# A change to a kernel

A Trainium2 kernel in Tile. Each change is traced through the code before it is run; then its result is given, and at the end why.

## The reference

~~~python
import numpy as np
import jax
import jax.numpy as jnp
def _softmax(x, axis=-1):
    return jax.nn.softmax(x, axis=axis)
def _gelu(x):
    return jax.nn.gelu(x, approximate=True)
def _silu(x):
    return jax.nn.silu(x)
def _sigmoid(x):
    return jax.nn.sigmoid(x)
def _layernorm(x, axis=-1, eps=1e-05):
    m = jnp.mean(x, axis=axis, keepdims=True)
    v = jnp.var(x, axis=axis, keepdims=True)
    return (x - m) / jnp.sqrt(v + eps)
def _scatter_add(tgt, idx, src, axis=0):
    return tgt.at[idx].add(src)
def _segment_sum(src, seg, n):
    return jax.ops.segment_sum(src, seg, n)
kernel_name = 'mk_sandwich_d1_jaxref_r2_a9e720'
def setup_inputs(seed: int=0):
    np.random.seed(seed)
    _w = jnp.asarray
    def _L0_attn_setup():
        import jax, jax.numpy as jnp
        import numpy as np
        H = 16
        W = 128
        NEG = -1000000000.0
        key = jax.random.key(seed)
        k1, k2 = jax.random.split(key)
        x = jax.random.normal(k1, (4, 2048, 512), dtype=jnp.float32)
        w_qkv = jax.random.normal(k2, (512, 1536), dtype=jnp.float32) * 0.02
        return {'x': x, 'w_qkv': w_qkv}
    _L0_attn_in = _L0_attn_setup()
    def _L0_ffn_setup():
        import jax, jax.numpy as jnp
        import numpy as np
        B, S, H, F, E = (8, 1024, 512, 2048, 8)
        INIT_LAMBDA = 0.2
        key = jax.random.key(seed)
        ks = jax.random.split(key, 12)
        std = 0.02
        return {'hidden_states': jax.random.normal(ks[0], (B, S, H), jnp.float32), 'gate_w1': jax.random.normal(ks[1], (H, H), jnp.float32) * 0.01, 'gate_b1': jnp.zeros((H,), jnp.float32), 'gate_w2': jax.random.normal(ks[2], (E, H), jnp.float32) * 0.01, 'gate_b2': jnp.full((E,), INIT_LAMBDA, jnp.float32), 'W1': jax.random.normal(ks[3], (F, H), jnp.float32) * std, 'b1': jax.random.normal(ks[4], (F,), jnp.float32) * std, 'W2': jax.random.normal(ks[5], (H, F), jnp.float32) * std, 'b2': jax.random.normal(ks[6], (H,), jnp.float32) * std, 'TW1': jax.random.normal(ks[7], (E, F, H), jnp.float32) * std, 'Tb1': jax.random.normal(ks[8], (E, F), jnp.float32) * std, 'TW2': jax.random.normal(ks[9], (E, H, F), jnp.float32) * std, 'Tb2': jax.random.normal(ks[10], (E, H), jnp.float32) * std}
    _L0_ffn_in = _L0_ffn_setup()
    _d = {'L0_attn_x': _L0_attn_in['x'], 'L0_attn_w_qkv': _L0_attn_in['w_qkv'], 'L0_ffn_gate_w1': _L0_ffn_in['gate_w1'], 'L0_ffn_gate_b1': _L0_ffn_in['gate_b1'], 'L0_ffn_gate_w2': _L0_ffn_in['gate_w2'], 'L0_ffn_gate_b2': _L0_ffn_in['gate_b2'], 'L0_ffn_W1': _L0_ffn_in['W1'], 'L0_ffn_b1': _L0_ffn_in['b1'], 'L0_ffn_W2': _L0_ffn_in['W2'], 'L0_ffn_b2': _L0_ffn_in['b2'], 'L0_ffn_TW1': _L0_ffn_in['TW1'], 'L0_ffn_Tb1': _L0_ffn_in['Tb1'], 'L0_ffn_TW2': _L0_ffn_in['TW2'], 'L0_ffn_Tb2': _L0_ffn_in['Tb2']}
    _x0 = _d['L0_attn_x']
    _d['L0_attn_x'] = jax.random.normal(jax.random.fold_in(jax.random.key(seed), 1), (4, 2048, 512), dtype=_x0.dtype)
    del _x0
    return _d
def reference(L0_attn_x, L0_attn_w_qkv, L0_ffn_gate_w1, L0_ffn_gate_b1, L0_ffn_gate_w2, L0_ffn_gate_b2, L0_ffn_W1, L0_ffn_b1, L0_ffn_W2, L0_ffn_b2, L0_ffn_TW1, L0_ffn_Tb1, L0_ffn_TW2, L0_ffn_Tb2):
    def _L0_attn_ref(x, w_qkv):
        import jax, jax.numpy as jnp
        import numpy as np
        H = 16
        W = 128
        NEG = -1000000000.0
        B, L, D = x.shape
        E = D // H
        nw = L // W
        qkv = x @ w_qkv
        q, k, v = jnp.split(qkv, 3, axis=-1)
        def to_win(t):
            return t.reshape(B, L, H, E).transpose(0, 2, 1, 3).reshape(B, H, nw, W, E)
        q, k, v = map(to_win, (q, k, v))
        pad = lambda t: jnp.pad(t, ((0, 0), (0, 0), (1, 1), (0, 0), (0, 0)))
        kp, vp = (pad(k), pad(v))
        k_ctx = jnp.concatenate([kp[:, :, i:i + nw] for i in range(3)], axis=3)
        v_ctx = jnp.concatenate([vp[:, :, i:i + nw] for i in range(3)], axis=3)
        scale = E ** (-0.5)
        scores = jnp.einsum('bhnqe,bhnke->bhnqk', q * scale, k_ctx)
        key_pos = (jnp.arange(nw)[:, None] - 1) * W + jnp.arange(3 * W)[None, :]
        valid = (key_pos >= 0) & (key_pos < L)
        scores = jnp.where(valid[None, None, :, None, :], scores, NEG)
        attn = jax.nn.softmax(scores, axis=-1)
        out = jnp.einsum('bhnqk,bhnke->bhnqe', attn, v_ctx)
        return out.reshape(B, H, L, E).transpose(0, 2, 1, 3).reshape(B, L, D)
    def _L0_ffn_ref(hidden_states, gate_w1, gate_b1, gate_w2, gate_b2, W1, b1, W2, b2, TW1, Tb1, TW2, Tb2):
        import jax, jax.numpy as jnp
        import numpy as np
        B, S, H, F, E = (8, 1024, 512, 2048, 8)
        INIT_LAMBDA = 0.2
        x = hidden_states
        h = jax.nn.relu(jnp.einsum('bsh,oh->bso', x, gate_w1) + gate_b1)
        g = jnp.einsum('bso,eo->bse', h, gate_w2) + gate_b2
        g = g.mean(axis=1)
        mW1 = W1 + jnp.einsum('be,efh->bfh', g, TW1)
        mb1 = b1 + g @ Tb1
        mW2 = W2 + jnp.einsum('be,ehf->bhf', g, TW2)
        mb2 = b2 + g @ Tb2
        u = jax.nn.gelu(jnp.einsum('bsh,bfh->bsf', x, mW1) + mb1[:, None, :])
        out = jnp.einsum('bsf,bhf->bsh', u, mW2) + mb2[:, None, :]
        return out
    x = L0_attn_x
    x = x + _layernorm(_L0_attn_ref(_layernorm(x, axis=-1), L0_attn_w_qkv), axis=-1)
    x = x + _layernorm(_L0_ffn_ref(_layernorm(x, axis=-1), L0_ffn_gate_w1, L0_ffn_gate_b1, L0_ffn_gate_w2, L0_ffn_gate_b2, L0_ffn_W1, L0_ffn_b1, L0_ffn_W2, L0_ffn_b2, L0_ffn_TW1, L0_ffn_Tb1, L0_ffn_TW2, L0_ffn_Tb2), axis=-1)
    return x
_drawn_inputs = setup_inputs
def setup_inputs(seed=0):
    import zlib
    import numpy as np
    out = dict(_drawn_inputs(seed))
    spreads = {'L0_ffn_gate_b1': (0.0, 0.737), 'L0_ffn_gate_b2': (0.20000000298023224, 0.2)}
    factors = {'L0_ffn_gate_w1': 3.548, 'L0_ffn_Tb1': 4.153, 'L0_ffn_Tb2': 2.72}
    for name, (base, spread) in spreads.items():
        noise = np.random.default_rng([zlib.crc32(name.encode()), seed]).standard_normal(out[name].shape)
        drawn = base * np.exp(spread * noise) if base else spread * noise
        out[name] = jnp.asarray(drawn.astype(out[name].dtype))
    for name, factor in factors.items():
        out[name] = (out[name] * factor).astype(out[name].dtype)
    return out
~~~

## The kernel

This version passes the check below.

~~~python
from contextlib import ExitStack
import concourse.bass as bass
import concourse.tile as tile
from concourse import mybir
from concourse.bass import ts
from concourse.masks import make_identity
from concourse._compat import with_exitstack
F32 = mybir.dt.float32
AF = mybir.ActivationFunctionType
ALU = mybir.AluOpType
AX = mybir.AxisListType
PSUM = bass.MemoryType.PSUM
DRAM = bass.MemoryType.DRAM
P = 128
NB, L, D = 4, 2048, 512
H, E = 16, 32
W = 128
NW = L // W
KC = D // P
TB = 512
WB = TB // W
NBLK = L // TB
FF = 2048
NX = 8
FC = FF // P
HX = NX // 2
EPS = 1e-5
QSCALE = float(E) ** -0.5
@with_exitstack
def sandwich(ctx: ExitStack, tc: tile.TileContext, x, w_qkv, gw1, gb1, gw2, gb2, w1, b1, w2, b2, tw1, tb1, tw2, tb2, out):
    nc = tc.nc
    ctx.enter_context(tc.manual_schedule())
    const = ctx.enter_context(tc.tile_pool(name="const", bufs=1))
    small = ctx.enter_context(tc.tile_pool(name="small", bufs=4))
    mix = ctx.enter_context(tc.tile_pool(name="mix", bufs=2))
    wp = ctx.enter_context(tc.tile_pool(name="wp", bufs=1))
    dram = ctx.enter_context(tc.tile_pool(name="dram", bufs=1, space=DRAM))
    NBK = NB * NBLK
    NWA = NB * NW
    NS = NWA * KC
    HC = FC // 2
    Q = D // 2
    ident = const.tile([P, P], F32, name="ident")
    ones = const.tile([1, P], F32, name="ones")
    mhalf = const.tile([P, 1], F32, name="mhalf")
    g_all = [const.tile([P, NX], F32, name=f"g{b}") for b in range(NB)]
    mb1_all = [const.tile([P, FC], F32, name=f"mb1_{b}") for b in range(NB)]
    gw1_sb = const.tile([P, KC, D], F32, name="gw1_sb")
    gw2_sb = const.tile([P, KC, NX], F32, name="gw2_sb")
    gb1_sb = const.tile([P, KC], F32, name="gb1_sb")
    gb2_row = const.tile([P, NX], F32, name="gb2_row")
    gb2_col = const.tile([NX, 1], F32, name="gb2_col")
    b1_sb = const.tile([P, FC], F32, name="b1_sb")
    tb1_sb = const.tile([P, NX, FC], F32, name="tb1_sb")
    b2_sb = const.tile([1, D], F32, name="b2_sb")
    tb2_sb = const.tile([NX, D], F32, name="tb2_sb")
    x1_d = {W_: dram.tile([P, D], F32, name=f"x1d_{W_}") for W_ in range(NWA)}
    xT_d = {K: dram.tile([P, KC, TB], F32, name=f"xTd_{K}") for K in range(NBK)}
    m1_d = {
        (b, c, i): dram.tile([P, 2, n, Q], F32, name=f"m1d_{b}_{c}_{i}")
        for b in range(NB)
        for c in range(0, HC, 2)
        for i, n in enumerate((4, 3))
    }
    m2_d = {b: dram.tile([P, 7, HC, Q], F32, name=f"m2d_{b}") for b in range(NB)}
    mb2_d = {b: dram.tile([P, D], F32, name=f"mb2d_{b}") for b in range(NB)}
    A11, A12, S1, S2, S4, S3, A22 = range(7)
    def stats(src, tag):
        st = small.tile([P, 6], F32, tag="st", name=f"st_{tag}")
        nc.vector.bn_stats(st, src)
        mv = small.tile([P, 2], F32, tag="mv", name=f"mv_{tag}")
        nc.vector.bn_aggr(mv, st)
        ve = small.tile([P, 1], F32, tag="ve", name=f"ve_{tag}")
        nc.gpsimd.tensor_scalar(ve, mv[:, 1:2], EPS, None, ALU.add)
        rs = small.tile([P, 1], F32, tag="rs", name=f"rs_{tag}")
        nc.gpsimd.tensor_tensor(rs, ve, mhalf, ALU.pow)
        return mv, rs
    def normalize(dst, src, sm):
        mv, rs = sm
        nc.vector.tensor_scalar(dst, src, mv[:, 0:1], rs, ALU.subtract, ALU.mult)
    def mixer():
        todo = [(b, s, c, e) for b in range(NB) for s in range(2) for c in range(HC) for e in range(NX)]
        ets, accs = {}, {}
        late = []
        def halves(t):
            return t.rearrange("(h c) p d -> c p h d", h=2)
        def load(n):
            b, s, c, e = todo[n]
            base, exps = ((w1, tw1), (w2, tw2))[s]
            if e == 0:
                acc = mix.tile([P, 2, D], F32, tag="acc", name=f"acc_{b}_{s}_{c}")
                nc.sync.dma_start(acc, halves(base)[c])
                accs[b, s, c] = acc
            et = mix.tile([P, 2, D], F32, tag="exps", bufs=4, name=f"exps_{b}_{s}_{c}_{e}")
            nc.sync.dma_start(et, halves(exps[e])[c])
            ets[n] = et
        def store(b, s, c, acc, sums):
            rows = acc.rearrange("p h (q d) -> p h q d", d=Q)
            if s == 0:
                early, later = (m1_d[b, c - c % 2, i][:, c % 2] for i in range(2))
                nc.sync.dma_start(early[:, A11 : A12 + 1, :], rows[:, 0])
                nc.sync.dma_start(early[:, S1 : S2 + 1, :], sums[:, 0:2, :])
                nc.sync.dma_start(later[:, S4 - 4, :], sums[:, 2, :])
                nc.sync.dma_start(later[:, S3 - 4 : A22 - 3, :], rows[:, 1])
            else:
                nc.sync.dma_start(m2_d[b][:, A11 : A12 + 1, c, :], rows[:, :, 0, :])
                nc.sync.dma_start(m2_d[b][:, S1 : S4 + 1, c, :], sums)
                nc.sync.dma_start(m2_d[b][:, S3 : A22 + 1, c, :], rows[:, :, 1, :])
        for n in range(3):
            load(n)
        for n, (b, s, c, e) in enumerate(todo):
            if n + 3 < len(todo):
                load(n + 3)
            for f in late:
                f()
            late = []
            acc = accs[b, s, c]
            nc.vector.scalar_tensor_tensor(acc, ets.pop(n), g_all[b][:, e : e + 1], acc, ALU.mult, ALU.add)
            yield
            if e == NX - 1:
                del accs[b, s, c]
                q = [[acc[:, h, j * Q : (j + 1) * Q] for j in range(2)] for h in range(2)]
                a11, a12, a21, a22 = (q[i][j] if s == 0 else q[j][i] for i in range(2) for j in range(2))
                sums = mix.tile([P, 3, Q], F32, tag="sums", bufs=1, name=f"sums_{b}_{s}_{c}")
                nc.vector.tensor_tensor(sums[:, 0, :], a21, a22, ALU.add)
                nc.vector.tensor_tensor(a21, a11, a21, ALU.subtract)
                nc.vector.tensor_tensor(sums[:, 1, :], sums[:, 0, :], a11, ALU.subtract)
                nc.vector.tensor_tensor(sums[:, 2, :], a12, sums[:, 1, :], ALU.subtract)
                late.append(lambda b=b, s=s, c=c, acc=acc, sums=sums: store(b, s, c, acc, sums))
                yield
        for f in late:
            f()
    def gate_matmuls(pm, xT, oc, kcs=range(KC)):
        for kc in kcs:
            nc.tensor.matmul(pm, lhsT=gw1_sb[:, kc, ts(oc, P)], rhs=xT[:, kc, :], start=(kc == 0), stop=(kc == KC - 1))
    def gate_sum(pm, K, oc, hsum, spare):
        hr = spare(f"hr_{K}_{oc}")
        k = K % NBLK
        nc.scalar.activation(hr, pm, AF.Relu, bias=gb1_sb[:, oc : oc + 1], accum_out=hsum[:, oc, k : k + 1])
    def gate_half(pm, xT, ocs, kcs):
        for n, oc in enumerate(ocs):
            for kc in kcs[n]:
                nc.tensor.matmul(
                    pm[:, n * Q : (n + 1) * Q],
                    lhsT=gw1_sb[:, kc, ts(oc, P)],
                    rhs=xT[:, kc, :],
                    start=(n == kc == 0),
                    stop=True,
                    skip_group_check=True,
                )
    def gate_half_sum(pm, ocs, col, spare):
        hr = spare(f"hrl_{ocs[0]}_{col}")
        for n, oc in enumerate(ocs):
            part = slice(n * Q, (n + 1) * Q)
            nc.scalar.activation(
                hr[:, part],
                pm[:, part],
                AF.Relu,
                bias=gb1_sb[:, oc : oc + 1],
                accum_out=hsum_of[NB - 1][:, oc, col : col + 1],
            )
    def gate_end(b, hsum, spare, bank):
        hm = small.tile([P, KC], F32, tag="hm", name=f"hm_{b}")
        gc = small.tile([NX, 1], F32, tag="gc", name=f"gc_{b}")
        hbs = []
        gcb = small.tile([NX, P], F32, tag="gcb", bufs=1, name=f"gcb_{b}")
        def means():
            nc.vector.tensor_reduce(hm, hsum, AX.X, ALU.add)
            nc.vector.tensor_scalar(hm, hm, 1.0 / L, None, ALU.mult)
            hb = spare(f"hb_{b}").rearrange("p (k t) -> p k t", t=P)
            nc.vector.tensor_copy(hb, hm.unsqueeze(2).to_broadcast([P, KC, P]))
            hbs.append(hb)
        def experts():
            pg = bank(f"pg_{b}")
            for kc in range(KC):
                nc.tensor.matmul(pg[:, :NX], lhsT=hbs[0][:, kc, :], rhs=gw2_sb[:, kc, :], start=(kc == 0), stop=(kc == KC - 1))
            for kc in range(KC):
                nc.tensor.matmul(
                    pg[:NX, NX : NX + 1],
                    lhsT=gw2_sb[:, kc, :],
                    rhs=hm[:, kc : kc + 1],
                    start=(kc == 0),
                    stop=(kc == KC - 1),
                )
            nc.vector.tensor_tensor(gc, pg[:NX, NX : NX + 1], gb2_col, ALU.add)
            nc.vector.tensor_tensor(g_all[b], pg[:, :NX], gb2_row, ALU.add)
            nc.vector.tensor_copy(gcb, gc.to_broadcast([NX, P]))
            mb1 = mb1_all[b]
            for e in range(NX):
                nc.vector.scalar_tensor_tensor(
                    mb1, tb1_sb[:, e, :], g_all[b][:, e : e + 1], b1_sb if e == 0 else mb1, ALU.mult, ALU.add
                )
        def biases():
            pb = bank(f"pb_{b}")
            nc.tensor.matmul(pb, lhsT=gcb, rhs=tb2_sb, start=True, stop=False)
            nc.tensor.matmul(pb, lhsT=ones, rhs=b2_sb, start=False, stop=True)
            mb2 = spare(f"mb2s_{b}")
            nc.vector.tensor_copy(mb2, pb)
            nc.sync.dma_start(mb2_d[b], mb2)
        return means, experts, biases
    win = {}
    oT_last = const.tile([P, KC, P], F32, name="oT_last")
    hsum_of = {
        b: const.tile([P, KC, NBLK + (b == NB - 1)], F32, name=f"hsum_{b}") for b in range(NB)
    }
    def out_transposes(W_, pt):
        for g in range(KC):
            nc.tensor.transpose(pt[:, g, :], win[W_]["oT"][:, g, :], ident)
    def out_scaled(W_, pt):
        st = win[W_]
        rden = small.tile([P, H], F32, tag="rden", name=f"rden_{W_}")
        nc.vector.reciprocal(rden, st["den"])
        a = st["a"]
        nc.vector.tensor_tensor(
            a.rearrange("p (h e) -> p h e", e=E),
            pt.rearrange("p g (r e) -> p (g r) e", e=E),
            rden.unsqueeze(2).to_broadcast([P, H, E]),
            ALU.mult,
        )
        st["sb"] = stats(a, f"b{W_}")
    def residual(W_):
        st = win[W_]
        x1 = st["x1"]
        normalize(x1, st["a"], st["sb"])
        nc.vector.tensor_tensor(x1, x1, st["x"], ALU.add)
        nc.sync.dma_start(x1_d[W_], x1)
        st["sc"] = stats(x1, f"c{W_}")
    def normed(W_):
        st = win[W_]
        normalize(st["xn2"], st["x1"], st["sc"])
    def xn2_transposes(W_, pt):
        for kc in range(KC):
            nc.tensor.transpose(pt[:, kc, :], win[W_]["xn2"][:, ts(kc, P)], ident)
    def xn2_store(W_, pt):
        K, w = divmod(W_, WB)
        xo = win[W_]["xo"]
        nc.scalar.copy(xo, pt)
        nc.sync.dma_start(xT_d[K][:, :, ts(w, P)], xo)
        del win[W_]
    xT_of, tT_of, w1_of = {}, {}, {}
    def load_block(K):
        xT_of[K] = wp.tile([P, KC, TB], F32, tag="w0", name=f"fxT_{K}")
        nc.sync.dma_start(xT_of[K], xT_d[K])
    def quarters(K):
        xT = xT_of[K]
        return [xT[:, 2 * i : 2 * i + 2, j * Q : (j + 1) * Q] for i in range(2) for j in range(2)]
    def right_sums(K):
        b11, b12, b21, b22 = quarters(K)
        t = tT_of[K] = wp.tile([P, 4, 2, Q], F32, tag="w1", name=f"tT_{K}")
        nc.vector.tensor_tensor(t[:, 0], b12, b11, ALU.subtract)
        nc.vector.tensor_tensor(t[:, 2], b22, b12, ALU.subtract)
        nc.vector.tensor_tensor(t[:, 1], b22, t[:, 0], ALU.subtract)
        nc.vector.tensor_tensor(t[:, 3], b21, t[:, 1], ALU.subtract)
    def load_first(b, c, i, pool, tag):
        w1_of[c, i] = pool.tile([P, 2, (4, 3)[i], Q], F32, tag=tag, name=f"w1_{c}_{i}_{b}")
        nc.sync.dma_start(w1_of[c, i], m1_d[b, c, i])
    blend = mixer()
    with ExitStack() as actx:
        qkvp = actx.enter_context(tc.tile_pool(name="qkvp", bufs=2))
        work = actx.enter_context(tc.tile_pool(name="work", bufs=2))
        wp2 = actx.enter_context(tc.tile_pool(name="wp2", bufs=1))
        ps_s = actx.enter_context(tc.tile_pool(name="ps_s", bufs=2, space=PSUM))
        ps_t = actx.enter_context(tc.tile_pool(name="ps_t", bufs=2, space=PSUM))
        ps_o = actx.enter_context(tc.tile_pool(name="ps_o", bufs=1, space=PSUM))
        ps_m = actx.enter_context(tc.tile_pool(name="ps_m", bufs=1, space=PSUM))
        def load_tile(K, t, tag, bufs):
            b, k = divmod(K, NBLK)
            xt = qkvp.tile([P, D], F32, tag=tag, bufs=bufs, name=f"{tag}_{K}_{t}")
            nc.sync.dma_start(xt, x[b, k * TB + t * P : k * TB + (t + 1) * P])
            return xt
        x_of, xs_of, xn_of, xnT_of, q_of, k_of, v_of, gT_of = {}, {}, {}, {}, {}, {}, {}, {}
        for t in range(WB):
            x_of[0, t] = load_tile(0, t, "x", 4)
        wqkv = [wp.tile([P, KC, D], F32, tag=f"w{i}", name=f"wqkv_{i}") for i in range(3)]
        for i in range(3):
            nc.sync.dma_start(wqkv[i], w_qkv[:, ts(i, D)].rearrange("(k p) o -> p k o", p=P))
        make_identity(nc, ident)
        nc.gpsimd.memset(ones, 1.0)
        nc.gpsimd.memset(mhalf, -0.5)
        def load_rest():
            nc.sync.dma_start(gw1_sb, gw1.rearrange("(k p) o -> p k o", p=P))
            nc.sync.dma_start(gw2_sb, gw2.rearrange("(k p) e -> p k e", p=P))
            nc.sync.dma_start(gb1_sb, gb1)
            nc.sync.dma_start(gb2_row, gb2.rearrange("e o -> o e").to_broadcast([P, NX]))
            nc.sync.dma_start(gb2_col, gb2)
            nc.sync.dma_start(b1_sb, b1)
            nc.sync.dma_start(tb1_sb, tb1)
            nc.sync.dma_start(b2_sb, b2)
            nc.sync.dma_start(tb2_sb, tb2)
        def norm_stats(K, t):
            xs_of[K, t] = stats(x_of[K, t], f"a{K}_{t}")
        def norm_tile(K, t):
            xn = xn_of[K, t] = x_of.pop((K, t))
            normalize(xn, xn, xs_of.pop((K, t)))
        def place_tile(K, t, evac):
            if t == 0:
                xnT_of[K] = qkvp.tile([P, KC, TB], F32, tag="xnT", bufs=2, name=f"xnT_{K}")
            pt = ps_t.tile([P, KC, P], F32, tag="pt", name=f"pt_a{K}_{t}")
            xn = xn_of.pop((K, t))
            for kc in range(KC):
                nc.tensor.transpose(pt[:, kc, :], xn[:, ts(kc, P)], ident)
            evac(xnT_of[K][:, :, ts(t, P)], pt)
        def project(K, i, m, pm, kcs=range(KC)):
            if m == 0 and kcs[0] == 0:
                d, name = (q_of, k_of, v_of)[i], "qkv"[i]
                d[K] = qkvp.tile([P, KC, TB], F32, tag=name, name=f"{name}_{K}")
            xnT = xnT_of[K]
            for kc in kcs:
                if i < 2:
                    l, r = wqkv[i][:, kc, ts(m, P)], xnT[:, kc, :]
                else:
                    l, r = xnT[:, kc, ts(m, P)], wqkv[2][:, kc, :]
                nc.tensor.matmul(pm, lhsT=l, rhs=r, start=(kc == 0), stop=(kc == KC - 1))
        def projected(K, i, m, pm):
            if i == 0:
                nc.scalar.mul(q_of[K][:, m, :], pm, QSCALE)
            elif i == 1:
                nc.vector.tensor_copy(k_of[K][:, m, :], pm)
            else:
                nc.scalar.copy(v_of[K][:, m, :], pm)
        def left_factors(i):
            w = wqkv[i]
            l11, l12, l21, l22 = (w[:, 2 * j : 2 * j + 2, h * Q : (h + 1) * Q] for h in range(2) for j in range(2))
            pool, tag = (wp2, f"s{i}") if i else (wp, "w3")
            s = pool.tile([P, 3, 2, Q], F32, tag=tag, name=f"wsum_{i}")
            nc.vector.tensor_tensor(s[:, 0], l21, l22, ALU.add)
            nc.vector.tensor_tensor(l21, l11, l21, ALU.subtract)
            nc.vector.tensor_tensor(s[:, 1], s[:, 0], l11, ALU.subtract)
            nc.vector.tensor_tensor(s[:, 2], l12, s[:, 1], ALU.subtract)
            lefts[i] = {"11": l11, "12": l12, "22": l22, "S1": s[:, 0], "S2": s[:, 1], "S3": l21, "S4": s[:, 2]}
        def right_factors(K, part):
            x = xnT_of[K]
            r11, r12, r21, r22 = (x[:, 2 * i : 2 * i + 2, j * Q : (j + 1) * Q] for i in range(2) for j in range(2))
            if part == 0:
                t = work.tile([P, 3, 2, Q], F32, tag="tx", bufs=1, name=f"tx_{K}")
                rights[K] = {"11": r11, "21": r21, "22": r22, "T1": t[:, 0], "T2": t[:, 1], "T3": r12, "T4": t[:, 2]}
                nc.vector.tensor_tensor(t[:, 0], r12, r11, ALU.subtract)
                nc.vector.tensor_tensor(t[:, 1], r22, t[:, 0], ALU.subtract)
            else:
                t = rights[K]
                nc.vector.tensor_tensor(r12, r22, r12, ALU.subtract)
                nc.vector.tensor_tensor(t["T4"], r21, t["T2"], ALU.subtract)
        lefts, rights, bank = {}, {}, {}
        products = (
            ("12", "21", True, (0, 0), False),
            ("11", "11", True, (0, 0), True),
            ("S2", "T2", False, (0, 1), False),
            ("S3", "T3", False, (1, 1), False),
            ("22", "T4", False, (1, 0), False),
            ("S1", "T1", True, (1, 1), True),
            ("S4", "22", False, (0, 1), True),
        )
        def product(K, i, u, half):
            l, r, begins, _, _ = products[u]
            if begins and half == 0:
                bank[0] = ps_m.tile([P, 2, Q], F32, tag="pm", name=f"pm_{K}_{i}_{u}")
            if u < 2 and half == 0:
                rights.setdefault(K, {"11": xnT_of[K][:, :2, :Q], "21": xnT_of[K][:, 2:, :Q]})
            left, right = lefts[i][l], rights[K][r]
            for kc in range(2):
                a, b = (left, right) if i < 2 else (right, left)
                nc.tensor.matmul(
                    bank[0][:, half, :],
                    lhsT=a[:, kc, ts(half, P)],
                    rhs=b[:, kc, :],
                    start=(begins and half == kc == 0),
                    stop=True,
                    skip_group_check=True,
                )
        def produced(K, i, u):
            d = (q_of, k_of, v_of)[i]
            if u == 0:
                d[K] = qkvp.tile([P, KC, TB], F32, tag="qkv"[i], name=f"{'qkv'[i]}_{K}")
            _, _, _, (row, col), added = products[u]
            if i == 2:
                row, col = col, row
            to = d[K][:, 2 * row : 2 * row + 2, col * Q : (col + 1) * Q]
            if added and i == 0:
                nc.vector.scalar_tensor_tensor(to, bank[0], QSCALE, to, ALU.mult, ALU.add)
            elif added:
                nc.vector.tensor_tensor(to, bank[0], to, ALU.add)
            elif i == 0:
                nc.scalar.mul(to, bank[0], QSCALE)
            else:
                nc.scalar.copy(to, bank[0])
        def span_of(W_):
            b, w = divmod(W_, NW)
            lo, hi = max(w - 1, 0), min(w + 1, NW - 1)
            return b * NW + lo, hi - lo + 1
        def open_window(W_):
            win[W_] = {
                "nm": small.tile([P, H], F32, tag="nm", name=f"nm_{W_}"),
                "den": small.tile([P, H], F32, tag="den", name=f"den_{W_}"),
                "pr": {},
                "prT": {},
            }
            if W_ == NWA - 1:
                win[W_]["oT"] = oT_last
                return
            win[W_] |= {
                **dict.fromkeys(("a", "x1", "xn2"), work.tile([P, D], F32, tag="x1", name=f"x1_{W_}")),
                "oT": work.tile([P, KC, P], F32, tag="oT", name=f"oT_{W_}"),
                "xo": work.tile([P, KC, P], F32, tag="xo", name=f"xo_{W_}"),
                "x": load_tile(W_ // WB, W_ % WB, "xr", 2),
            }
        def scores(i):
            W_, g = divmod(i, KC)
            lo, nk = span_of(W_)
            if g == 0:
                open_window(W_)
            st = win[W_]
            q = q_of[W_ // WB]
            runs = []
            for kb in sorted({j // WB for j in range(lo, lo + nk)}):
                js = [j for j in range(lo, lo + nk) if j // WB == kb]
                runs.append((kb, js[0] % WB, len(js), (js[0] - lo) * W))
            scs = [ps_s.tile([P, 2, TB], F32, tag="sc", name=f"sc_{i}_{u}") for u in range(2)]
            for r in range(4):
                rows = slice(r * E, (r + 1) * E)
                for kb, j0, nj, col in runs:
                    nc.tensor.matmul(
                        scs[r // 2][:, r % 2, col : col + nj * W],
                        lhsT=q[rows, g, ts(W_ % WB, W)],
                        rhs=k_of[kb][rows, g, j0 * W : (j0 + nj) * W],
                        start=True,
                        stop=True,
                    )
            for u in range(2):
                h = g * 4 + u * 2
                nc.vector.tensor_reduce(
                    st["nm"][:, h : h + 2], scs[u][:, :, : nk * W], AX.X, ALU.max, negate=True
                )
            st["sc", g] = scs
        def exponentials(i, heads):
            W_, g = divmod(i, KC)
            nk = span_of(W_)[1]
            st = win[W_]
            scs = st["sc", g]
            for r in heads:
                h = g * 4 + r
                pr = work.tile([P, 3 * W], F32, tag="pr", bufs=8, name=f"pr_{i}_{r}")
                nc.scalar.activation(
                    pr[:, : nk * W],
                    scs[r // 2][:, r % 2, : nk * W],
                    AF.Exp,
                    bias=st["nm"][:, h : h + 1],
                    accum_out=st["den"][:, h : h + 1],
                )
                st["pr"][h] = pr
        def turn(i, j):
            W_, g = divmod(i, KC)
            st = win[W_]
            pt = ps_t.tile([P, 4, W], F32, tag="pt", name=f"ptp_{i}_{j}")
            for r in range(4):
                nc.tensor.transpose(pt[:, r, :], st["pr"][g * 4 + r][:, ts(j, W)], ident)
            prT = work.tile([P, 4, W], F32, tag="prT", bufs=4, name=f"prT_{i}_{j}")
            nc.scalar.copy(prT, pt)
            st["prT"][g, j] = prT
        def values(i):
            W_, g = divmod(i, KC)
            lo, nk = span_of(W_)
            st = win[W_]
            if g == 0:
                st["po"] = ps_o.tile([P, KC, P], F32, tag="po", name=f"po_{W_}")
            for j in range(nk):
                kb, jj = divmod(lo + j, WB)
                prT = st["prT"].pop((g, j))
                for r in range(4):
                    h = g * 4 + r
                    nc.tensor.matmul(
                        st["po"][r * E : (r + 1) * E, g, :],
                        lhsT=v_of[kb][:, jj, h * E : (h + 1) * E],
                        rhs=prT[:, r, :],
                        start=(j == 0),
                        stop=(j == nk - 1),
                    )
            if g == KC - 1:
                nc.scalar.copy(st["oT"], st.pop("po"))
        slots = range(-16, NS + 64)
        fore = {i: None for i in slots}
        dense = {i: None for i in slots}
        aux = {i: [] for i in slots}
        rest = {i: [] for i in slots}
        first = {i: [] for i in slots}
        late = {i: [] for i in slots}
        for K in range(1, NBK):
            s0 = 4 * (4 * K - 5)
            if K > 1:
                for t in range(WB):
                    i = s0 - 14 + 4 * t if K > 2 else s0 + t - 3
                    rest[i - 2].append(lambda K=K, t=t: x_of.__setitem__((K, t), load_tile(K, t, "x", 4)))
                    rest[i].append(lambda K=K, t=t: norm_stats(K, t))
                    rest[i + 1].append(lambda K=K, t=t: norm_tile(K, t))
                    aux[s0 + t].append(lambda K=K, t=t: place_tile(K, t, nc.scalar.copy))
            if K > 1:
                for part in range(2):
                    rest[s0 + 4 + part].append(lambda K=K, part=part: right_factors(K, part))
            for i in range(3):
                for u in range(7):
                    (fore if u % 2 else dense)[s0 + 4 + 4 * i + (u + 1) // 2] = (
                        lambda half, K=K, i=i, u=u: product(K, i, u, half),
                        lambda K=K, i=i, u=u: produced(K, i, u),
                    )
        def spare(name):
            return work.tile([P, TB], F32, tag="hr", name=name)
        def spare_bank(name):
            return ps_t.tile([P, KC, P], F32, tag="pt", name=name).rearrange("p k t -> p (k t)")
        def load_gate(K):
            gT_of[K] = qkvp.tile([P, KC, TB], F32, tag="xnT", bufs=2, name=f"gT_{K}")
            nc.sync.dma_start(gT_of[K], xT_d[K])
        def gate_tile(K, oc, half):
            if half == 0:
                bank[0] = ps_m.tile([P, TB], F32, tag="pm", name=f"pmg_{K}_{oc}")
            gate_matmuls(bank[0], gT_of[K], oc, range(2 * half, 2 * half + 2))
        gate_at = {K: 4 * (4 * (K + 3) - 5) for K in range(11)} | {11: 204, 12: 220, 13: 236, 14: 248}
        for K, s0 in gate_at.items():
            first[s0 - 2].append(lambda K=K: load_gate(K))
            for oc in range(KC):
                dense[s0 + oc] = (
                    lambda half, K=K, oc=oc: gate_tile(K, oc, half),
                    lambda K=K, oc=oc: gate_sum(bank[0], K, oc, hsum_of[K // NBLK], spare),
                )
            if K % NBLK == NBLK - 1:
                b = K // NBLK
                for j, f in enumerate(gate_end(b, hsum_of[b], spare, spare_bank)):
                    late[s0 + KC + j].append(f)
        def load_gate_half():
            gT_of[NBK - 1] = qkvp.tile([P, KC, Q], F32, tag="xnT", bufs=2, name="gT_half")
            nc.sync.dma_start(gT_of[NBK - 1], xT_d[NBK - 1][:, :, :Q])
        def gate_half_tile(ocs, half):
            if half == 0:
                bank[0] = ps_m.tile([P, TB], F32, tag="pm", name=f"pmgl_{ocs[0]}")
            gate_half(bank[0], gT_of[NBK - 1], ocs, (range(KC), ()) if half == 0 else ((), range(KC)))
        rest[252].append(load_gate_half)
        for n, i in enumerate((254, 255)):
            ocs = (2 * n, 2 * n + 1)
            dense[i] = (
                lambda half, ocs=ocs: gate_half_tile(ocs, half),
                lambda ocs=ocs: gate_half_sum(bank[0], ocs, NBLK - 1, spare),
            )
        def via_pt(fill, use, W_, tag):
            pt = ps_t.tile([P, KC, P], F32, tag="pt", name=f"{tag}_{W_}")
            fill(W_, pt)
            use(W_, pt)
        for W_ in range(NWA - 1):
            aux[4 * W_ + 4].append(lambda W_=W_: via_pt(out_transposes, out_scaled, W_, "pto"))
            rest[4 * W_ + 5].append(lambda W_=W_: residual(W_))
            rest[4 * W_ + 6].append(lambda W_=W_: normed(W_))
            i = 4 * W_ + 8 if W_ < 58 and W_ % WB != 1 else 4 * W_ + 7
            aux[i].append(lambda W_=W_: via_pt(xn2_transposes, xn2_store, W_, "ptx"))
        first[240].append(lambda: load_first(0, 0, 0, wp, "w2"))
        first[240].append(lambda: load_first(0, 0, 1, wp, "w3"))
        first[240].append(lambda: load_block(0))
        rest[243].append(lambda: right_sums(0))
        for t in range(WB):
            norm_stats(0, t)
        for t in range(WB):
            norm_tile(0, t)
            place_tile(0, t, nc.scalar.copy)
        for t in range(WB):
            x_of[1, t] = load_tile(1, t, "x", 4)
        load_rest()
        for n, (i, m) in enumerate((i, m) for i in range(3) for m in range(KC)):
            if n % 2 == 0:
                pair = ps_s.tile([P, 2, TB], F32, tag="sc", name=f"pm0_{n}")
            project(0, i, m, pair[:, n % 2, :])
            projected(0, i, m, pair[:, n % 2, :])
            if m == KC - 1:
                left_factors(i)
            if n in (2, 3, 4, 5):
                norm_stats(1, n - 2)
            if n in (5, 6, 7, 8):
                norm_tile(1, n - 5)
            if n in (8, 9, 10, 11):
                place_tile(1, n - 8, nc.vector.tensor_copy)
        for part in range(2):
            right_factors(1, part)
        scores(0)
        exponentials(0, range(4))
        MIXED = (0, 0, 1, 2, 1, 1, 1, 2, 1, 1, 1, 2, 1, 1, 2, 2)
        for i in range(NS):
            W_, g = divmod(i, KC)
            nk = span_of(W_)[1]
            for f in first[i]:
                f()
            if i + 1 < NS:
                scores(i + 1)
            more = i + 1 < NS
            if fore[i]:
                fore[i][0](0)
                fore[i][0](1)
                if more:
                    exponentials(i + 1, (0, 1))
                fore[i][1]()
            for f in rest[i]:
                f()
            if i >= 84:
                for _ in range(MIXED[i % 16]):
                    next(blend)
            turn(i, 0)
            turn(i, 1)
            if dense[i]:
                dense[i][0](0)
            if more:
                exponentials(i + 1, (2,) if fore[i] else (0, 1))
            if nk == 3:
                turn(i, 2)
            if more:
                exponentials(i + 1, (3,) if fore[i] else (2, 3))
            if dense[i]:
                dense[i][0](1)
                dense[i][1]()
            for f in aux[i][:1]:
                f()
            values(i)
            for f in aux[i][1:] + late[i]:
                f()
    with ExitStack() as fctx:
        wts = fctx.enter_context(tc.tile_pool(name="wts", bufs=1, reuse_waits="tile"))
        io = fctx.enter_context(tc.tile_pool(name="io", bufs=2, reuse_waits="tile"))
        ps_x = fctx.enter_context(tc.tile_pool(name="ps_x", bufs=2, space=PSUM, reuse_waits="tile"))
        ps_y = fctx.enter_context(tc.tile_pool(name="ps_y", bufs=1, space=PSUM, reuse_waits="tile"))
        x1s, us, t1s, w2s, mb2_of = {}, {}, {}, {}, {}
        sets = [(K, c) for K in range(NBK) for c in range(0, HC, 2)]
        def home(c, i):
            return (wts, f"w1_{c}_{i}") if c else (wp, f"w{2 + i}")
        def left(n, which):
            i, j = divmod(which, 4)
            return w1_of[sets[n][1], i][:, :, j]
        def product(bank, factor, right, start):
            for f in range(2):
                for kc in range(2):
                    nc.tensor.matmul(
                        bank[:, f, :],
                        lhsT=factor[:, f, kc * P : (kc + 1) * P],
                        rhs=right[:, kc, :],
                        start=(start and f == 0 and kc == 0),
                        stop=True,
                        skip_group_check=True,
                    )
        def gelu(K, c, u, half, src):
            for f in range(2):
                nc.scalar.activation(
                    u[:, f, half * Q : (half + 1) * Q],
                    src[:, f, :],
                    AF.Gelu_apprx_tanh,
                    bias=mb1_all[K // NBLK][:, c + f : c + f + 1],
                )
        def begin(n):
            K, c = sets[n]
            b11, b12, b21, b22 = quarters(K)
            for cc in (c, c + HC):
                us[cc] = wts.tile([P, 2, TB], F32, tag=f"u{cc}", name=f"u{cc}_{K}")
            S = {
                "u": us[c],
                "u_": us[c + HC],
                "X": ps_x.tile([P, 2, Q], F32, tag="x", name=f"px_{n}"),
                "Z": ps_x.tile([P, 2, Q], F32, tag="z", name=f"pz_{n}"),
            }
            for name in "av":
                S[name] = io.tile([P, 2, Q], F32, tag="cp", bufs=5, name=f"cp{name}_{n}")
            product(S["X"], left(n, A11), b11, True)
            nc.scalar.copy(S["a"], S["X"])
            product(S["Z"], left(n, S1), tT_of[K][:, 0], True)
            nc.scalar.copy(S["v"], S["Z"])
            return S
        def middle(n, S, before, step):
            K, c = sets[n]
            b11, b12, b21, b22 = quarters(K)
            t, X, Z = tT_of[K], S["X"], S["Z"]
            Y = ps_y.tile([P, 2, Q], F32, tag="y", bufs=1, name=f"py_{n}")
            product(Y, left(n, A12), b21, True)
            step()
            nc.vector.tensor_tensor(S["a"], Y, S["a"], ALU.add)
            product(X, left(n, S2), t[:, 1], False)
            S["b"] = io.tile([P, 2, Q], F32, tag="cp", bufs=5, name=f"cpb_{n}")
            nc.scalar.copy(S["b"], X)
            if before:
                end(*before)
            gelu(K, c, S["u"], 0, S["a"])
            product(Z, left(n, S4), b22, False)
            step()
            nc.vector.tensor_tensor(S["b"], Z, S["b"], ALU.add)
            product(X, left(n, S3), t[:, 2], False)
            step()
            nc.vector.tensor_tensor(S["v"], X, S["v"], ALU.add)
            step()
        def end(n, S):
            K, c = sets[n]
            product(S["X"], left(n, A22), tT_of[K][:, 3], False)
            gelu(K, c, S["u"], 1, S["b"])
            gelu(K, c + HC, S["u_"], 1, S["v"])
            gelu(K, c + HC, S["u_"], 0, S["X"])
            b12, b22 = S["u"][:, :, Q:], S["u_"][:, :, Q:]
            t1s[c] = wts.tile([P, 2, Q], F32, tag=f"t1_{c}", name=f"t1_{c}_{K}")
            nc.gpsimd.tensor_tensor(t1s[c], b12, S["u"][:, :, :Q], ALU.subtract)
            nc.gpsimd.tensor_tensor(b12, b22, b12, ALU.subtract)
            b, k = divmod(K, NBLK)
            if k == NBLK - 1 and b + 1 < NB:
                for i in range(2):
                    load_first(b + 1, c, i, *home(c, i))
        order = [A11, S1, A12, S2, S4, S3, A22]
        def load_second(g):
            K, j = divmod(g, 7)
            if K < NBK:
                w2s[g] = wts.tile([P, HC, Q], F32, tag="w2s", bufs=3, name=f"w2s_{g}")
                nc.sync.dma_start(w2s[g], m2_d[K // NBLK][:, order[j]])
        def product2(K, j, bank, right, start, closing=None):
            w = w2s.pop(7 * K + j)
            for c in range(HC):
                if c == 2 and closing:
                    end(*closing)
                for t in range(2):
                    nc.tensor.matmul(
                        bank[:, t, :],
                        lhsT=right(c - c % 2)[:, c % 2, ts(t, P)],
                        rhs=w[:, c, :],
                        start=(start and c == t == 0),
                        stop=True,
                        skip_group_check=True,
                    )
            load_second(7 * K + j + 3)
        def bank2(tag, name):
            return ps_y.tile([P, 2, Q], F32, tag=tag, name=name)
        def second(K, closing, steps, load_x1):
            mb = mb2_of[K // NBLK]
            mlo, mhi = (mb[:, i * Q : (i + 1) * Q].unsqueeze(1).to_broadcast([P, 2, Q]) for i in range(2))
            y = {h: io.tile([P, 2, D], F32, tag=f"y{h}", bufs=1, name=f"y{h}_{K}") for h in range(2)}
            (c11, c21), (c12, c22) = ((y[h][:, :, :Q], y[h][:, :, Q:]) for h in range(2))
            add = lambda out, bank, other: nc.vector.tensor_tensor(out, bank, other, ALU.add)
            b11 = lambda c: us[c][:, :, :Q]
            t3 = lambda c: us[c][:, :, Q:]
            b21 = lambda c: us[c + HC][:, :, :Q]
            b22 = lambda c: us[c + HC][:, :, Q:]
            t1 = lambda c: t1s[c]
            X, Z, Y = bank2("x2", f"px2_{K}"), bank2("z2", f"pz2_{K}"), bank2("y2", f"py2_{K}")
            product2(K, 0, X, b11, True, closing)
            steps()
            add(c11, X, mlo)
            yield
            product2(K, 1, Z, t1, True)
            steps()
            add(c22, Z, mhi)
            yield
            product2(K, 2, Y, b21, True)
            for c in range(0, HC, 2):
                nc.gpsimd.tensor_tensor(t1s[c], b22(c), t1s[c], ALU.subtract)
            steps()
            add(c11, Y, c11)
            yield
            product2(K, 3, X, t1, False)
            for c in range(0, HC, 2):
                nc.gpsimd.tensor_tensor(b21(c), b21(c), t1s[c], ALU.subtract)
            steps()
            add(c12, X, mlo)
            yield
            product2(K, 4, Z, b22, False)
            steps()
            add(c12, Z, c12)
            load_x1(K, 2)
            load_x1(K, 3)
            yield
            product2(K, 5, X, t3, False)
            steps()
            add(c21, X, mhi)
            add(c22, X, c22)
            yield
            Y = bank2("y2", f"py2b_{K}")
            product2(K, 6, Y, b21, True)
            sm = [stats(y[1][:, t, :], f"d{K}_{t + 2}") for t in range(2)]
            steps()
            add(c21, Y, c21)
            for t in range(2):
                finish(K, t + 2, y[1][:, t, :], sm[t])
            for t in range(2):
                pending.append((K, t, y[0][:, t, :], stats(y[0][:, t, :], f"d{K}_{t}")))
                load_x1(K, t)
            yield
        def load_x1(K, t):
            x1s[K, t] = io.tile([P, D], F32, tag="x1", name=f"fx1_{K}_{t}")
            nc.sync.dma_start(x1s[K, t], x1_d[K * WB + t])
        def finish(K, t, y, sm):
            b, k = divmod(K, NBLK)
            x1 = x1s.pop((K, t))
            normalize(y, y, sm)
            nc.vector.tensor_tensor(x1, x1, y, ALU.add)
            nc.sync.dma_start(out[b, k * TB + t * P : k * TB + (t + 1) * P], x1)
        last = NWA - 1
        gT_last = []
        places = [io.tile([P, 2, D], F32, tag=f"y{h}", bufs=1, name=f"last_{h}") for h in range(2)]
        win[last] |= {
            "a": places[0][:, 0, :],
            "xo": places[0][:, 1, :].rearrange("p (k t) -> p k t", t=P),
            "x1": places[1][:, 0, :],
            "xn2": places[1][:, 1, :],
            "x": io.tile([P, D], F32, tag="x1", name="x_last"),
        }
        def in_bank(fill, use):
            pt = bank2("x2", f"pl_{use.__name__}").rearrange("p a (b t) -> p (a b) t", t=P)
            fill(last, pt)
            use(last, pt)
        def spare(name):
            return io.tile([P, 2, Q], F32, tag="cp", bufs=5, name=name).rearrange("p a b -> p (a b)")
        def spare_bank(name):
            return ps_x.tile([P, 2, Q], F32, tag="x", name=name).rearrange("p a b -> p (a b)")
        def load_gate_last():
            gT_last.append(wp.tile([P, KC, Q], F32, tag="w0", name="gT_last"))
            nc.sync.dma_start(gT_last[0], xT_d[NBK - 1][:, :, Q:])
        def gate_last(n):
            ocs = (2 * n, 2 * n + 1)
            pm = ps_x.tile([P, 2, Q], F32, tag="xz"[n], name=f"pmg_last_{n}").rearrange("p a b -> p (a b)")
            gate_half(pm, gT_last[0], ocs, (range(KC), range(KC)))
            gate_half_sum(pm, ocs, NBLK, spare)
        last_end = gate_end(NB - 1, hsum_of[NB - 1], spare, spare_bank)
        hooks = {
            ("set", 0): [lambda: in_bank(out_transposes, out_scaled)],
            ("set", 1): [lambda: residual(last)],
            ("set", 2): [lambda: normed(last)],
            ("set", 3): [lambda: in_bank(xn2_transposes, xn2_store)],
            ("product", 0, 0): [load_gate_last],
            ("product", 0, 2): [lambda: gate_last(0), lambda: gate_last(1)],
            ("product", 0, 4): [last_end[0]],
            ("product", 0, 5): [last_end[1]],
            ("product", 0, 6): [last_end[2]],
        }
        for c in range(0, HC, 2):
            for i in range(2):
                if c:
                    load_first(0, c, i, *home(c, i))
        nc.sync.dma_start(win[last]["x"], x[NB - 1, L - P :])
        for g in range(3):
            load_second(g)
        pending = []
        def step():
            next(blend, None)
        def steps():
            for _ in range(3):
                next(blend, None)
        def nothing():
            pass
        for K in range(NBK):
            b, k = divmod(K, NBLK)
            if k == 0:
                mb2_of[b] = io.tile([P, D], F32, tag="mb2", bufs=1, name=f"mb2_{b}")
                nc.sync.dma_start(mb2_of[b], mb2_d[b])
            before = None
            for c in range(0, HC, 2):
                n = K * (HC // 2) + c // 2
                S = begin(n)
                middle(n, S, before, nothing if K == 0 or (k == NBLK - 1 and b + 1 < NB) else step)
                before = (n, S)
                if pending:
                    finish(*pending.pop(0))
                for f in hooks.get(("set", n), ()):
                    f()
            for j, _ in enumerate(second(K, before, steps, load_x1)):
                if j == 3 and K + 1 < NBK:
                    load_block(K + 1)
                if j == 5 and K + 1 < NBK:
                    right_sums(K + 1)
                for f in hooks.get(("product", K, j), ()):
                    f()
        for p in pending:
            finish(*p)
_INS = ["x", "w_qkv", "gw1", "gb1", "gw2", "gb2", "w1", "b1", "w2", "b2", "tw1", "tb1", "tw2", "tb2"]
def kernel(
    L0_attn_x,
    L0_attn_w_qkv,
    L0_ffn_gate_w1,
    L0_ffn_gate_b1,
    L0_ffn_gate_w2,
    L0_ffn_gate_b2,
    L0_ffn_W1,
    L0_ffn_b1,
    L0_ffn_W2,
    L0_ffn_b2,
    L0_ffn_TW1,
    L0_ffn_Tb1,
    L0_ffn_TW2,
    L0_ffn_Tb2,
):
    import numpy as np
    import concourse.bacc as bacc
    from concourse.bass_utils import run_bass_kernel_spmd
    a = np.asarray
    laid = {
        "x": a(L0_attn_x),
        "w_qkv": a(L0_attn_w_qkv),
        "gw1": a(L0_ffn_gate_w1).T,
        "gb1": a(L0_ffn_gate_b1).reshape(KC, P).T,
        "gw2": a(L0_ffn_gate_w2).T,
        "gb2": a(L0_ffn_gate_b2).reshape(NX, 1),
        "w1": a(L0_ffn_W1).reshape(FC, P, KC, P).transpose(0, 3, 2, 1).reshape(FC, P, D),
        "b1": a(L0_ffn_b1).reshape(FC, P).T,
        "w2": a(L0_ffn_W2).T.reshape(FC, P, D),
        "b2": a(L0_ffn_b2).reshape(1, D),
        "tw1": a(L0_ffn_TW1).reshape(NX, FC, P, KC, P).transpose(0, 1, 4, 3, 2).reshape(NX, FC, P, D),
        "tb1": a(L0_ffn_Tb1).reshape(NX, FC, P).transpose(2, 0, 1),
        "tw2": a(L0_ffn_TW2).transpose(0, 2, 1).reshape(NX, FC, P, D),
        "tb2": a(L0_ffn_Tb2),
    }
    nc = bacc.Bacc("TRN2", target_bir_lowering=False, num_devices=1)
    arrays, args = {}, []
    for name in _INS:
        arr = np.ascontiguousarray(laid[name])
        arrays[f"in_{name}"] = arr
        args.append(nc.dram_tensor(f"in_{name}", arr.shape, mybir.dt.from_np(arr.dtype), kind="ExternalInput").ap())
    args.append(nc.dram_tensor("out_0", (NB, L, D), F32, kind="ExternalOutput").ap())
    with tile.TileContext(nc) as tc:
        sandwich(tc, *args)
    r = run_bass_kernel_spmd(nc, [arrays], core_ids=[0])
    return r.results[0]["out_0"]
~~~

## The check

Each version is built for the chip and then run in the instruction-level simulator with its race detector on. The run must end, and the outputs must be finite and agree with the reference within bounds. A version can fail by a data race, a semaphore race, a deadlock, NaN or inf, wrong values, a read of memory that it has not written, or a refusal by the build. The simulator fills memory that was never written with NaN and refuses most reads of bytes that still belong to an earlier tile. Tile gives a tile its slot at its first write; tiles of one tag take their slots in the order in which the code first writes them, while other ready work may be reordered; a deadlock over slots is found when the kernel is built.

## Change 1, to the kernel above

~~~diff
--- before.py
+++ after.py
@@ -831,13 +831,12 @@
         for g in range(3):
             load_second(g)
         pending = []
-        def step():
-            next(blend, None)
-        def steps():
-            for _ in range(3):
-                next(blend, None)
-        def nothing():
-            pass
+        def mixing(*counts):
+            counts = iter(counts)
+            def steps():
+                for _ in range(next(counts)):
+                    next(blend, None)
+            return steps
         for K in range(NBK):
             b, k = divmod(K, NBLK)
             if k == 0:
@@ -847,13 +846,19 @@
             for c in range(0, HC, 2):
                 n = K * (HC // 2) + c // 2
                 S = begin(n)
-                middle(n, S, before, nothing if K == 0 or (k == NBLK - 1 and b + 1 < NB) else step)
+                if n < 2:
+                    step = mixing(0, 0, 0, 0)
+                elif K == 0 or (k == NBLK - 1 and b + 1 < NB):
+                    step = mixing(0, 1, 0, 1)
+                else:
+                    step = mixing(1, 1, 1, 1)
+                middle(n, S, before, step)
                 before = (n, S)
                 if pending:
                     finish(*pending.pop(0))
                 for f in hooks.get(("set", n), ()):
                     f()
-            for j, _ in enumerate(second(K, before, steps, load_x1)):
+            for j, _ in enumerate(second(K, before, mixing(3, 3, 3, 3, 3, 2, 1), load_x1)):
                 if j == 3 and K + 1 < NBK:
                     load_block(K + 1)
                 if j == 5 and K + 1 < NBK:
~~~

### Trace

**1. The hunks, in order.**
- Hunk 1 removes `step`, `steps` and `nothing`. It adds `mixing(*counts)`, a closure whose k-th call advances `blend` by the k-th count.
- Hunk 2 passes `middle` the counts (0,0,0,0) for n<2, (0,1,0,1) for the rest of K=0 and for K=3, 7, 11, and (1,1,1,1) otherwise.
- Hunk 3 passes `second` the counts (3,3,3,3,3,2,1) in place of 3 at each of seven calls.
- No tile, tag, shape or bank is altered. What moves is the place in program order of the mixer's instructions: loads of `exps`/`acc`, vector updates, and stores to `m1_d` and `m2_d`.

**2. Do the count iterators run dry?** `middle` calls `step()` after the Y product, after Z's product, after X's S3 product and after the final add, so four calls against four counts. `second` calls `steps()` once after each of `product2(K, 0..6)`, so seven calls against seven counts. Each set and each K gets a fresh `mixing(...)`. No `StopIteration` escapes from `next(counts)`, and `next(blend, None)` has a default.

**3. When the mixer emits a store.** `todo` holds 4·2·8·8 = 512 items. Each yields once, and `e == NX - 1` yields once more after the sums, so a chunk (b,s,c) takes 9 calls and the whole generator 576 yields. The store sits in `late`, and `for f in late: f()` runs it on the following call. With chunk index q = (2b+s)·8+c, the store is emitted in call 9(q+1)+1.
- q=0: call 10.
- q=15 (last of b=0): call 145.
- q=63 (b=3, s=1, c=7): call 577, the call that runs the trailing loop and ends the generator.

**4. Calls made in attention.** `MIXED` sums to 3+5+5+6 = 19 over 16 entries. For i=84..95, entries 4..15 give 16. For i=96..255, ten rounds give 190. The total is 206, unchanged. Batch 0's stores end at call 145, before `load_second(0..2)`, and `m1_d[0,0,*]` is read at i=240 after 16+9·19 = 187 calls, when its stores (calls 10 and 19) exist.

**5. Calls made in the FFN, new counts.**
- K=0: n=2,3 give 4, then `second` gives 18: 228.
- K=1, 2: 16+18 = 34 each: 262, 296.
- K=3: 4·2+18 = 26: 322.
- K=4, 5, 6: 356, 390, 424.
- K=7: 450.
- K=8, 9, 10: 484, 518, 552.
- K=11: 560 after its four `middle`s, 578 at its end.

The total still passes 577, so the mixer does finish within K=11. The question is whether it finishes before its readers.

**6. Is `g_all` written before the mixer reads it?** `g_all[1]` is written at `late[145]` and first needed in call 145. By i=192 only 130 calls were made, so it is in time. `g_all[2]` comes at `late[209]` and is needed in call 289. `g_all[3]` comes at hook ("product", 0, 5), with the count near 225, and is needed in call 433. The new calls at n=2,3 of K=0 are calls 207 to 210, batch 1. These close.

**7. `m1_d` readers.** `end` at k=3 calls `load_first(b + 1, c, i, ...)`.
- b+1=1: last store in call 217, and K=3 starts at 296.
- b+1=2: last store (q=39) in call 361, and K=7 starts at 424.
- b+1=3: last store (q=55) in call 505, and K=11 starts at 552.

All three are written earlier in program order.

**8. `m2_d` readers.** `product2(K, j, ...)` ends with `load_second(7 * K + j + 3)`, before that j's `steps()`. At j=4 the argument is 7(K+1), the next block's first factor, so K=3, 7, 11 read the next batch's `m2_d` with only the calls of j=0..3 made.
- K=3: 296+8+12 = 316 calls. Batch 1's last store (q=31) is in call 289. In time.
- K=7: 424+8+12 = 444 calls. Batch 2's last store (q=47) is in call 433. In time.
- K=11: 552+8+12 = 572 calls. Batch 3's last store (q=63) is in call 577. Five calls short.

**9. Counter-check on the old schedule.** K=0 gave 21 (227). K=1, 2 gave 37 each (301), K=3 gave 21 (322). K=4..6 reached 433, K=7 454, K=8..10 565. At K=11 j=4 the count was 565+0+12 = 577, exactly the call that emits q=63's store. The passing code had no slack, and the change takes five calls away.

**10. What bytes are read.** `load_second(84)` runs `nc.sync.dma_start(w2s[g], m2_d[K // NBLK][:, order[j]])` with K=12, b=3, `order[0]` = A11, over all eight c. q=62 was stored in call 568, so c=0..6 are present. The c=7 slice of A11 is written only by `m2_d[b][:, A11 : A12 + 1, c, :]` in call 577. `load_second(85)` at j=5 reads S1 after 575 calls, also before c=7. `load_second(86)` at j=6 comes after 577 calls and is complete. `m2_d[3]` is its own DRAM tile with no other writer, so nothing was ever put in those bytes.

**11. Can scheduling save it?** The load stands before the store in program order, so the tracked relation is write-after-read: the store waits for the load. No dependency can make the earlier load wait for a later write. Both are also issued from `nc.sync`, load first. The miss is certain, not a matter of timing.

**12. Other places.** The late store waits for the finished load, and the load does not wait for the store, so no cycle arises between them. No tag gains a tile, and tiles of `exps`, `acc` and `sums` keep their order. The vector work added in K=0 touches mixer tiles only, apart from `g_all[1]`, already written.

**13. Weighing.** One fault is found and it holds on every schedule: at K=11, j=4, the load of batch 3's A11 takes the c=7 slice of `m2_d[3]` before any store to it. The forecast is a read of never-written DRAM. The NaN there would go through `w2s` into block 12's second product if the read itself were let through, which makes NaN the next likeliest label.

Verdict before the run: it reads memory that it has not written, or goes out of bounds (chance of passing: 3 in 100).

### Result

The version produced NaN or inf.

~~~text
NonfiniteError: m2d_3_206 has 32768 nan elements, 12.5%
~~~

## Trying a fix

Step 10 found this fault: `m2d_3_206` is `m2_d[3]`, and the 32768 NaN elements are 128 partitions times 256 columns, the c=7 slice. They are 12.5% of the eight slices of A11 that `load_second(84)` reads, five mixer calls short of the store in call 577.

~~~diff
--- before.py
+++ after.py
@@ -859,5 +859,5 @@
                 for f in hooks.get(("set", n), ()):
                     f()
-            for j, _ in enumerate(second(K, before, mixing(3, 3, 3, 3, 3, 2, 1), load_x1)):
+            for j, _ in enumerate(second(K, before, mixing(3, 3, 3, 3, 3, 2, 2), load_x1)):
                 if j == 3 and K + 1 < NBK:
                     load_block(K + 1)
~~~

One more call per block adds 11 before K=11, so 583 calls precede `load_second(84)`. Call 577 falls at K=11, j=1, before the reads at j=4 and j=5. Earlier deadlines gain slack, and `g_all[3]` still exists well before call 433. The uneven counts stay, with seven per block. No tile or tag changes; the remaining risk is a second fault behind the NaN, which the moved mixer work does not suggest. Chance of passing: 93 in 100.

The patched version passed the check.

The run confirms that the check passes with a final count of 2 (not run on a chip). The patch cures the fault: the last store now precedes load 84 in program order, so the load can wait for it. It gives up part of the change's taper, one of the three calls removed from each `second`. Passing `middle` (1,1,1,1) at K=11 would give 580 calls, also enough by count, but no run tested that.

## Why change 1 failed

The rule comes from the code: a load traced before its store cannot depend on it, so each `load_second` has to follow, in program order, the `blend` call that emits the last store to the bytes it reads. Before the change only an exact tie protected these lines: that call was the last one made before the load.

A chip would be harmed too (not run): the load would take whatever HBM held, and block 12's output would be wrong.

The trace in hindsight. The forecast of failure was right and the trace reached the real cause, though the verdict's first label, a read of unwritten memory, was not the one reported. Steps 8 to 10 decided it and hold, with the S1 load found short as well. Step 9's old count also recomputes, and it showed that the passing kernel had no slack. The NaN that step 13 ranked next is what was reported, in the DRAM tile itself. The patched version reaches load 84 after 583 calls, six past the store, and its pass bears the count out. No second fault showed.

To carry over. When a change alters how often an interleaved generator is advanced, recount the calls made before each reader's load, prefetch distance included, against the call that emits the last store, in every batch. A total that still reaches the end is not enough.
